# A change to a kernel

A Trainium2 kernel in Tile. Each change is traced through the code before it is run; then its result is given, and at the end why.

## The inputs

The reference program's inputs, by name, type and shape:

~~~text
x: float32 [16, 128, 256]
ctx_2048: float32 [16, 128, 256]
mask_BxS2_if1: int32 [16, 128]
L0_attn_W_to_kv: float32 [64, 256]
L0_attn_W_compress: float32 [32, 64]
L0_attn_ln_gamma: float32 [32]
L0_attn_ln_beta: float32 [32]
L0_attn_W_q_comp: float32 [32, 32]
L0_attn_W_kv_comp: float32 [64, 32]
L0_attn_W_comp2lat: float32 [64, 32]
L0_attn_W_out_res: float32 [256, 64]
L0_attn_b_out_res: float32 [256]
L0_xattn_w_q: float32 [256, 256]
L0_xattn_w_k: float32 [64, 256]
L0_xattn_w_v: float32 [64, 256]
L0_xattn_w_o: float32 [256, 256]
L0_xattn_b_o: float32 [256]
L0_ffn_gate_weight: float32 [32, 256]
L0_ffn_gate_up_proj: float32 [32, 192, 256]
L0_ffn_down_proj: float32 [32, 256, 96]
~~~

## The kernel

This version passes the check below.

~~~python
from contextlib import ExitStack
import numpy as np
import concourse.bass as bass
import concourse.tile as tile
from concourse import mybir
from concourse._compat import with_exitstack
F32 = mybir.dt.float32
I32 = mybir.dt.int32
AF = mybir.ActivationFunctionType
ALU = mybir.AluOpType
AX = mybir.AxisListType
PSUM = bass.MemoryType.PSUM
P = 128
B = 16
D = 256
KC = D // P
NG = 4
GB = B // NG
GT = GB * P
DC = 32
NH, NKV, HG, HD = 32, 8, 4, 8
NE, FF, TOPK = 32, 96, 8
THRESHOLD = 0.8
EPS = 1e-5
BIG = 3.0e38
EXPERT_PARTS = [slice(0, 4), slice(4, 12), slice(12, 22), slice(22, 32)]
C_COS, C_SIN, C_CAUSAL, C_IDENT, C_BM4, C_BM8, C_END = 0, 128, 256, 384, 512, 516, 520
@with_exitstack
def decoder_layer(
    ctx: ExitStack,
    tc: tile.TileContext,
    x: bass.AP,
    ctx_t: bass.AP,
    mask: bass.AP,
    w_kv: bass.AP,
    w_comp_t: bass.AP,
    ln_gb: bass.AP,
    w_qkv_t: bass.AP,
    w_c2l: bass.AP,
    w_res_t: bass.AP,
    b_res: bass.AP,
    xw_q_t: bass.AP,
    xw_k_t: bass.AP,
    xw_v_t: bass.AP,
    xw_o_t: bass.AP,
    xb_o: bass.AP,
    gate_t: bass.AP,
    w_gu_t: bass.AP,
    w_dn_t: bass.AP,
    table: bass.AP,
    out: bass.AP,
):
    nc = tc.nc
    const = ctx.enter_context(tc.tile_pool(name="const", bufs=1))
    small = ctx.enter_context(tc.tile_pool(name="small", bufs=4))
    work = ctx.enter_context(tc.tile_pool(name="work", bufs=2))
    tab = const.tile([P, C_END], F32, tag="tab", name="tab")
    nc.sync.dma_start(out=tab, in_=table)
    ident = tab[:, C_IDENT : C_IDENT + P]
    causal01 = tab[:, C_CAUSAL : C_CAUSAL + P]
    bm4 = tab[:, C_BM4 : C_BM4 + 4]
    bm8 = tab[:, C_BM8 : C_BM8 + 4]
    xres = const.tile([P, B, D], F32, tag="xres", name="xres")
    for g in range(NG):
        nc.sync.dma_start(
            out=xres[:, g * GB : (g + 1) * GB, :],
            in_=x[g * GT : (g + 1) * GT, :].rearrange("(b p) d -> p b d", p=P),
        )
    def load(shape, src, name, eng=nc.scalar):
        t = const.tile(shape, F32, tag=name, name=name)
        eng.dma_start(out=t, in_=src)
        return t
    wkv = load([64, D], w_kv, "wkv")
    wct = load([64, DC], w_comp_t, "wct")
    gb = load([P, 2], ln_gb, "gb")
    wqkv = load([P, 96], w_qkv_t, "wqkv")
    wc2l = load([64, P], w_c2l, "wc2l")
    wrt = load([64, D], w_res_t, "wrt")
    bres = load([P, D], b_res.partition_broadcast(P), "bres")
    xwq = load([P, KC, D], xw_q_t.rearrange("(c p) f -> p c f", p=P), "xwq")
    xwk = load([P, KC, D], xw_k_t.rearrange("(c p) f -> p c f", p=P), "xwk")
    xwv = load([P, KC, 64], xw_v_t.rearrange("(c p) f -> p c f", p=P), "xwv")
    xwo = load([P, KC, D], xw_o_t.rearrange("(c p) f -> p c f", p=P), "xwo")
    xbo = load([P, D], xb_o.partition_broadcast(P), "xbo")
    gate = load([P, KC, NE], gate_t.rearrange("(c p) f -> p c f", p=P), "gate")
    wgu = const.tile([P, KC, NE, 2 * FF], F32, tag="wgu", name="wgu")
    mhalf = const.tile([P, GB], F32, tag="mhalf", name="mhalf")
    nc.vector.memset(mhalf, -0.5)
    cmask = const.tile([P, P], F32, tag="cmask", name="cmask")
    nc.vector.tensor_scalar(cmask, causal01, -1.0e30, None, ALU.mult)
    xmask = const.tile([P, B, P], F32, tag="xmask", name="xmask")
    with tc.tile_pool(name="mload", bufs=1) as mp:
        mi = mp.tile([P, B, P], I32, name="mi")
        nc.scalar.dma_start(out=mi.rearrange("p b s -> p (b s)"), in_=mask.partition_broadcast(P))
        nc.vector.tensor_scalar(xmask, mi, 0, None, ALU.is_equal)
    nc.vector.tensor_tensor(
        xmask, xmask, causal01.unsqueeze(1).to_broadcast([P, B, P]), ALU.max
    )
    some = const.tile([P, B], F32, tag="some", name="some")
    nc.vector.tensor_reduce(some, xmask, AX.X, ALU.min)
    nc.vector.tensor_scalar(some, some, 1.0, None, ALU.is_lt)
    nc.vector.tensor_scalar(xmask, xmask, -BIG, None, ALU.mult)
    xn3t = const.tile([P, KC, B * P], F32, tag="xn3t", name="xn3t")
    comb = const.tile([P, B, NE], F32, tag="comb", name="comb")
    def rstd_of(var, name):
        ve = small.tile([P, GB], F32, tag="ve", name=f"ve_{name}")
        nc.vector.tensor_scalar(ve, var, EPS, None, ALU.add)
        rs = small.tile([P, GB], F32, tag="rs", name=f"rs_{name}")
        nc.gpsimd.tensor_tensor(rs, ve, mhalf, ALU.pow)
        return rs
    def normalise(dst, src, width, name):
        st = small.tile([P, GB, 6], F32, tag="st", name=f"st_{name}")
        mv = small.tile([P, GB, 2], F32, tag="mv", name=f"mv_{name}")
        for j in range(GB):
            nc.vector.bn_stats(st[:, j, :], src[:, j, :])
            nc.vector.bn_aggr(mv[:, j, :], st[:, j, :])
        rs = rstd_of(mv[:, :, 1], name)
        for j in range(GB):
            nc.vector.tensor_scalar(
                dst[:, j, :], src[:, j, :], mv[:, j, 0:1], rs[:, j : j + 1],
                ALU.subtract, ALU.mult,
            )
    def normalised_t(dst, g, ps_pool, name):
        xn = work.tile([P, GB, D], F32, tag="xn", bufs=1, name=f"xn_{name}")
        normalise(xn, xres[:, g * GB : (g + 1) * GB, :], D, name)
        for c in range(KC):
            tp = ps_pool.tile([P, GT], F32, tag="pt", name=f"tp_{name}_{c}")
            for j in range(GB):
                nc.tensor.transpose(
                    tp[:, j * P : (j + 1) * P], xn[:, j, c * P : (c + 1) * P], ident
                )
            if c == 0:
                nc.scalar.copy(dst[:, c, :], tp)
            else:
                nc.vector.tensor_copy(dst[:, c, :], tp)
    with ExitStack() as actx:
        apool = actx.enter_context(tc.tile_pool(name="apool", bufs=1))
        abuf = actx.enter_context(tc.tile_pool(name="abuf", bufs=2))
        pbuf = actx.enter_context(tc.tile_pool(name="pbuf", bufs=3))
        ps = actx.enter_context(tc.tile_pool(name="ps", bufs=2, space=PSUM))
        def softmax_t(s_ps, msk, rsum, name):
            st = pbuf.tile([P, 4, P], F32, tag="sm", name=f"sm_{name}")
            nc.vector.tensor_tensor(st, s_ps, msk.unsqueeze(1).to_broadcast([P, 4, P]), ALU.add)
            nm = small.tile([P, 4], F32, tag="nm", name=f"nm_{name}")
            nc.vector.tensor_reduce(nm, st, AX.X, ALU.max, negate=True)
            pr = pbuf.tile([P, 4, P], F32, tag="pr", name=f"pr_{name}")
            for j in range(4):
                nc.scalar.activation(
                    pr[:, j, :], st[:, j, :], AF.Exp,
                    bias=nm[:, j : j + 1], accum_out=rsum[:, j : j + 1],
                )
            tp = ps.tile([P, 4, P], F32, tag="pt", name=f"ptp_{name}")
            for j in range(4):
                nc.tensor.transpose(tp[:, j, :], pr[:, j, :], ident)
            pt = pbuf.tile([P, 4, P], F32, tag="pt", name=f"pt_{name}")
            nc.vector.tensor_copy(pt, tp)
            return pt
        wcc = apool.tile([P, KC, DC], F32, tag="wcc", name="wcc")
        for c in range(KC):
            wps = ps.tile([P, DC], F32, tag="mm", name=f"wcc_ps{c}")
            nc.tensor.matmul(wps, lhsT=wkv[:, c * P : (c + 1) * P], rhs=wct, start=True, stop=True)
            nc.scalar.copy(wcc[:, c, :], wps)
        wsum = apool.tile([64, D], F32, tag="wsum", name="wsum")
        nc.vector.tensor_tensor(wsum, wkv, wrt, ALU.add)
        wf = apool.tile([P, D], F32, tag="wf", name="wf")
        wf_ps = ps.tile([P, D], F32, tag="mm", name="wf_ps")
        nc.tensor.matmul(wf_ps, lhsT=wc2l, rhs=wsum, start=True, stop=True)
        nc.scalar.copy(wf, wf_ps)
        qs = DC ** -0.5
        wr = apool.tile([P, 5, DC], F32, tag="wr", name="wr")
        H2 = DC // 2
        nc.vector.tensor_scalar(wr[:, 0, :], wqkv[:, 0:DC], qs, None, ALU.mult)
        nc.vector.tensor_scalar(wr[:, 1, 0:H2], wqkv[:, H2:DC], -qs, None, ALU.mult)
        nc.vector.tensor_scalar(wr[:, 1, H2:DC], wqkv[:, 0:H2], qs, None, ALU.mult)
        nc.vector.tensor_copy(wr[:, 2, :], wqkv[:, DC : 2 * DC])
        nc.vector.tensor_scalar(wr[:, 3, 0:H2], wqkv[:, DC + H2 : 2 * DC], -1.0, None, ALU.mult)
        nc.vector.tensor_copy(wr[:, 3, H2:DC], wqkv[:, DC : DC + H2])
        nc.vector.tensor_copy(wr[:, 4, :], wqkv[:, 2 * DC : 3 * DC])
        wbd = apool.tile([P, 5, GB, DC], F32, tag="wbd", name="wbd")
        for i in range(5):
            nc.vector.tensor_tensor(
                wbd[:, i, :, :],
                wr[:, i, :].unsqueeze(1).to_broadcast([P, GB, DC]),
                bm4.unsqueeze(2).to_broadcast([P, GB, DC]),
                ALU.mult,
            )
        def latent_attention(g):
            b0 = g * GB
            xnt = abuf.tile([P, KC, GT], F32, tag="xnt", bufs=1, name=f"xnt_{g}")
            normalised_t(xnt, g, ps, f"a{g}")
            nc.gpsimd.tensor_tensor(
                xres[:, b0 : b0 + GB, :], xres[:, b0 : b0 + GB, :],
                bres.unsqueeze(1).to_broadcast([P, GB, D]), ALU.add,
            )
            c_ps = ps.tile([P, GB, DC], F32, tag="mm", name=f"c_ps_{g}")
            for j in range(GB):
                for c in range(KC):
                    nc.tensor.matmul(
                        c_ps[:, j, :], lhsT=xnt[:, c, j * P : (j + 1) * P], rhs=wcc[:, c, :],
                        start=(c == 0), stop=(c == KC - 1),
                    )
            c_sb = abuf.tile([P, GB, DC], F32, tag="c_sb", name=f"c_sb_{g}")
            nc.scalar.copy(c_sb, c_ps)
            cn = abuf.tile([P, GB, DC], F32, tag="cn", name=f"cn_{g}")
            normalise(cn, c_sb, DC, f"c{g}")
            ct_ps = ps.tile([P, P], F32, tag="mm", name=f"ct_ps_{g}")
            nc.tensor.transpose(ct_ps, cn.rearrange("p j d -> p (j d)"), ident)
            cht = abuf.tile([P, P], F32, tag="cht", name=f"cht_{g}")
            nc.vector.tensor_scalar(cht, ct_ps, gb[:, 0:1], gb[:, 1:2], ALU.mult, ALU.add)
            qk_ps = ps.tile([P, 4, P], F32, tag="s", name=f"qk_ps_{g}")
            for i in range(4):
                nc.tensor.matmul(
                    qk_ps[:, i, :], lhsT=wbd[:, i, :, :].rearrange("p j d -> p (j d)"), rhs=cht,
                    start=True, stop=True,
                )
            v_ps = ps.tile([P, P], F32, tag="mm", name=f"lv_ps_{g}")
            nc.tensor.matmul(
                v_ps, lhsT=cht, rhs=wbd[:, 4, :, :].rearrange("p j d -> p (j d)"),
                start=True, stop=True,
            )
            lv = abuf.tile([P, P], F32, tag="lv", name=f"lv_{g}")
            nc.scalar.copy(lv, v_ps)
            rot = abuf.tile([P, 4, P], F32, tag="rot", name=f"rot_{g}")
            for i in range(4):
                trig = tab[:, C_COS : C_COS + P] if i % 2 == 0 else tab[:, C_SIN : C_SIN + P]
                nc.vector.tensor_tensor(rot[:, i, :], qk_ps[:, i, :], trig, ALU.mult)
            lq = abuf.tile([P, 2, P], F32, tag="lq", name=f"lq_{g}")
            for i in range(2):
                nc.vector.tensor_tensor(
                    lq[:, i, :], rot[:, 2 * i, :], rot[:, 2 * i + 1, :], ALU.add
                )
            kbd = abuf.tile([P, GB, P], F32, tag="kbd", name=f"lkbd_{g}")
            nc.vector.tensor_tensor(
                kbd, lq[:, 1, :].unsqueeze(1).to_broadcast([P, GB, P]),
                bm4.unsqueeze(2).to_broadcast([P, GB, P]), ALU.mult,
            )
            s_ps = ps.tile([P, 4, P], F32, tag="s", name=f"ls_ps_{g}")
            nc.tensor.matmul(
                s_ps.rearrange("p j s -> p (j s)"), lhsT=lq[:, 0, :],
                rhs=kbd.rearrange("p j s -> p (j s)"), start=True, stop=True,
            )
            rsum = small.tile([P, GB], F32, tag="lrsum", name=f"lrsum_{g}")
            pt = softmax_t(s_ps, cmask, rsum, f"l{g}")
            o_ps = ps.tile([P, P], F32, tag="o", name=f"lo_ps_{g}")
            for j in range(GB):
                nc.tensor.matmul(
                    o_ps[j * DC : (j + 1) * DC, :], lhsT=lv[:, j * DC : (j + 1) * DC],
                    rhs=pt[:, j, :], start=True, stop=True,
                )
            rinv = small.tile([P, GB], F32, tag="lrinv", name=f"lrinv_{g}")
            nc.vector.reciprocal(rinv, rsum)
            rx = abuf.tile([P, GB, DC], F32, tag="lrx", name=f"lrx_{g}")
            nc.gpsimd.tensor_copy(rx, rinv.unsqueeze(2).to_broadcast([P, GB, DC]))
            rt_ps = ps.tile([P, P], F32, tag="mm", name=f"lrt_ps_{g}")
            nc.tensor.transpose(rt_ps, rx.rearrange("p j d -> p (j d)"), ident)
            rt = abuf.tile([P, P], F32, tag="lrt", name=f"lrt_{g}")
            nc.scalar.copy(rt, rt_ps)
            on = abuf.tile([P, P], F32, tag="lon", name=f"lon_{g}")
            nc.vector.tensor_tensor(on, o_ps, rt, ALU.mult)
            for j in range(GB):
                y_ps = ps.tile([P, D], F32, tag="mm", name=f"ly_ps_{g}_{j}")
                nc.tensor.matmul(
                    y_ps, lhsT=on[j * DC : (j + 1) * DC, :], rhs=wf[j * DC : (j + 1) * DC, :],
                    start=True, stop=True,
                )
                nc.vector.tensor_tensor(xres[:, b0 + j, :], y_ps, xres[:, b0 + j, :], ALU.add)
        NVB = 2
        vbd = [
            apool.tile([P, NKV, HG, HG * HD], F32, tag=f"vbd{i}", name=f"vbd{i}")
            for i in range(NVB)
        ]
        for t in vbd:
            nc.gpsimd.memset(t, 0.0)
        def cross_attention(g):
            b0 = g * GB
            ct = abuf.tile([P, KC, GT], F32, tag="ct", name=f"ct_{g}")
            nc.sync.dma_start(
                out=ct,
                in_=ctx_t[:, g * GT : (g + 1) * GT].rearrange("(c p) t -> p c t", p=P),
            )
            kt = abuf.tile([P, 2, GT], F32, tag="kt", name=f"kt_{g}")
            for h in range(2):
                k_ps = ps.tile([P, GT], F32, tag="mm", name=f"k_ps_{g}_{h}")
                for c in range(KC):
                    nc.tensor.matmul(
                        k_ps, lhsT=xwk[:, c, h * P : (h + 1) * P], rhs=ct[:, c, :],
                        start=(c == 0), stop=(c == KC - 1),
                    )
                nc.scalar.copy(kt[:, h, :], k_ps)
            xnt = abuf.tile([P, KC, GT], F32, tag="xnt", bufs=1, name=f"xnt2_{g}")
            normalised_t(xnt, g, ps, f"b{g}")
            nc.gpsimd.tensor_tensor(
                xres[:, b0 : b0 + GB, :], xres[:, b0 : b0 + GB, :],
                xbo.unsqueeze(1).to_broadcast([P, GB, D]), ALU.add,
            )
            qt = abuf.tile([P, 2, GT], F32, tag="qt", bufs=1, name=f"qt_{g}")
            for h in range(2):
                q_ps = ps.tile([P, GT], F32, tag="mm", name=f"q_ps_{g}_{h}")
                for c in range(KC):
                    nc.tensor.matmul(
                        q_ps, lhsT=xwq[:, c, h * P : (h + 1) * P], rhs=xnt[:, c, :],
                        start=(c == 0), stop=(c == KC - 1),
                    )
                nc.scalar.mul(qt[:, h, :], q_ps, HD ** -0.5)
            for j in range(GB):
                b = b0 + j
                tok = slice(j * P, (j + 1) * P)
                v_ps = ps.tile([P, NKV, HD], F32, tag="mm", name=f"v_ps_{b}")
                for c in range(KC):
                    nc.tensor.matmul(
                        v_ps.rearrange("p k d -> p (k d)"), lhsT=ct[:, c, tok], rhs=xwv[:, c, :],
                        start=(c == 0), stop=(c == KC - 1),
                    )
                v_sb = abuf.tile([P, NKV, HD], F32, tag="v_sb", name=f"v_sb_{b}")
                nc.scalar.copy(v_sb, v_ps)
                vb = vbd[b % NVB]
                for i in range(HG):
                    nc.gpsimd.tensor_copy(vb[:, :, i, i * HD : (i + 1) * HD], v_sb)
                kbd = abuf.tile([P, 2, HG, P], F32, tag="kbd", name=f"kbd_{b}")
                for h in range(2):
                    nc.gpsimd.tensor_tensor(
                        kbd[:, h, :, :],
                        kt[:, h, tok].unsqueeze(1).to_broadcast([P, HG, P]),
                        bm8.unsqueeze(2).to_broadcast([P, HG, P]), ALU.mult,
                    )
                rsum = small.tile([P, NH], F32, tag="rsum", name=f"rsum_{b}")
                o_ps = ps.tile([P, 2, P], F32, tag="o", name=f"o_ps_{b}")
                for k in range(NKV):
                    h, r = divmod(k, 4)
                    rows = slice(32 * r, 32 * r + 32)
                    s_ps = ps.tile([P, HG, P], F32, tag="s", name=f"s_ps_{b}_{k}")
                    nc.tensor.matmul(
                        s_ps.rearrange("p i s -> p (i s)"), lhsT=qt[rows, h, tok],
                        rhs=kbd[rows, h, :, :].rearrange("p i s -> p (i s)"),
                        start=True, stop=True,
                    )
                    pt = softmax_t(
                        s_ps, xmask[:, b, :], rsum[:, k * HG : (k + 1) * HG], f"x{b}_{k}"
                    )
                    for i in range(HG):
                        nc.tensor.matmul(
                            o_ps[rows, h, :], lhsT=vb[:, k, i, :], rhs=pt[:, i, :],
                            start=(i == 0), stop=(i == HG - 1),
                        )
                rinv = small.tile([P, NH], F32, tag="rinv", name=f"rinv_{b}")
                nc.vector.tensor_scalar(rinv, rsum, some[:, b : b + 1], None, ALU.mult)
                nc.vector.reciprocal(rinv, rinv)
                nc.vector.tensor_scalar(rinv, rinv, some[:, b : b + 1], None, ALU.mult)
                rx = abuf.tile([P, NH, HD], F32, tag="rx", name=f"rx_{b}")
                nc.gpsimd.tensor_copy(rx, rinv.unsqueeze(2).to_broadcast([P, NH, HD]))
                rt_ps = ps.tile([P, 2, P], F32, tag="mm", name=f"rt_ps_{b}")
                for h in range(2):
                    nc.tensor.transpose(
                        rt_ps[:, h, :],
                        rx[:, h * 16 : (h + 1) * 16, :].rearrange("p i d -> p (i d)"), ident,
                    )
                rt = abuf.tile([P, 2, P], F32, tag="rt", name=f"rt_{b}")
                nc.scalar.copy(rt, rt_ps)
                on = abuf.tile([P, 2, P], F32, tag="on", name=f"on_{b}")
                nc.vector.tensor_tensor(on, o_ps, rt, ALU.mult)
                y_ps = ps.tile([P, D], F32, tag="mm", name=f"y_ps_{b}")
                for h in range(2):
                    nc.tensor.matmul(
                        y_ps, lhsT=on[:, h, :], rhs=xwo[:, h, :], start=(h == 0), stop=(h == 1)
                    )
                nc.vector.tensor_tensor(xres[:, b, :], y_ps, xres[:, b, :], ALU.add)
        def route(g):
            b0 = g * GB
            normalised_t(xn3t[:, :, g * GT : (g + 1) * GT], g, ps, f"f{g}")
            l_ps = ps.tile([P, GB, NE], F32, tag="mm", name=f"l_ps_{g}")
            for j in range(GB):
                for c in range(KC):
                    nc.tensor.matmul(
                        l_ps[:, j, :], lhsT=xn3t[:, c, (b0 + j) * P : (b0 + j + 1) * P],
                        rhs=gate[:, c, :], start=(c == 0), stop=(c == KC - 1),
                    )
            lw = small.tile([P, GB, NE + TOPK], F32, tag="lw", name=f"lw_{g}")
            nc.gpsimd.memset(lw, -BIG)
            nc.vector.tensor_copy(lw[:, :, 0:NE], l_ps)
            top = small.tile([P, GB, TOPK], F32, tag="top", name=f"top_{g}")
            for j in range(GB):
                nc.vector.max(top[:, j, :], lw[:, j, 0:NE])
            ex = small.tile([P, GB, NE + TOPK], F32, tag="ex", name=f"ex_{g}")
            nc.vector.tensor_tensor(
                ex[:, :, 0:NE], lw[:, :, 0:NE], top[:, :, 0:1].to_broadcast([P, GB, NE]),
                ALU.subtract,
            )
            nc.vector.tensor_tensor(
                ex[:, :, NE:], top, top[:, :, 0:1].to_broadcast([P, GB, TOPK]), ALU.subtract
            )
            nc.scalar.activation(ex, ex, AF.Exp)
            s8 = small.tile([P, GB], F32, tag="s8", name=f"s8_{g}")
            nc.vector.tensor_reduce(s8, ex[:, :, NE:], AX.X, ALU.add)
            nc.vector.reciprocal(s8, s8)
            cum = small.tile([P, GB, TOPK], F32, tag="cum", name=f"cum_{g}")
            nc.vector.tensor_tensor(
                cum, ex[:, :, NE:], s8.unsqueeze(2).to_broadcast([P, GB, TOPK]), ALU.mult
            )
            for k in range(1, TOPK):
                nc.vector.tensor_tensor(
                    cum[:, :, k : k + 1], cum[:, :, k : k + 1], cum[:, :, k - 1 : k], ALU.add
                )
            act = small.tile([P, GB, TOPK], F32, tag="act", name=f"act_{g}")
            nc.vector.memset(act, 1.0)
            nc.vector.tensor_scalar(
                act[:, :, 1:TOPK], cum[:, :, 0 : TOPK - 1], THRESHOLD, None, ALU.is_lt
            )
            rep = small.tile([P, GB, TOPK], F32, tag="rep", name=f"rep_{g}")
            nc.vector.tensor_tensor(rep, top, act, ALU.mult)
            nc.vector.tensor_scalar(act, act, BIG, -BIG, ALU.mult, ALU.add)
            nc.vector.tensor_tensor(rep, rep, act, ALU.add)
            left = small.tile([P, GB, NE + TOPK], F32, tag="left", name=f"left_{g}")
            for j in range(GB):
                nc.vector.match_replace(left[:, j, :], rep[:, j, :], lw[:, j, :], -3.2e38)
            kept = small.tile([P, GB, NE], F32, tag="kept", name=f"kept_{g}")
            nc.vector.tensor_tensor(kept, left[:, :, 0:NE], lw[:, :, 0:NE], ALU.not_equal)
            nc.vector.tensor_tensor(kept, kept, ex[:, :, 0:NE], ALU.mult)
            sk = small.tile([P, GB], F32, tag="sk", name=f"sk_{g}")
            nc.vector.tensor_reduce(sk, kept, AX.X, ALU.add)
            nc.vector.reciprocal(sk, sk)
            nc.vector.tensor_tensor(
                comb[:, b0 : b0 + GB, :], kept, sk.unsqueeze(2).to_broadcast([P, GB, NE]),
                ALU.mult,
            )
        latent_attention(0)
        for es in EXPERT_PARTS:
            nc.sync.dma_start(
                out=wgu[:, :, es, :], in_=w_gu_t[:, es, :].rearrange("(c p) e f -> p c e f", p=P)
            )
        for g in range(NG):
            cross_attention(g)
            if g + 1 < NG:
                latent_attention(g + 1)
            route(g)
    with tc.tile_pool(name="wdn", bufs=1) as wdp, tc.tile_pool(
        name="hbuf", bufs=3
    ) as hbuf, tc.tile_pool(name="ps_gu", bufs=4, space=PSUM) as ps_gu, tc.tile_pool(
        name="ps_dn", bufs=4, space=PSUM
    ) as ps_dn:
        wdn = wdp.tile([FF, NE, D], F32, tag="wdn", name="wdn")
        for es in EXPERT_PARTS:
            nc.sync.dma_start(out=wdn[:, es, :], in_=w_dn_t[:, es, :])
        def up(g, e):
            halves = []
            for half in range(2):
                t = ps_gu.tile([FF, GT], F32, tag="gu", name=f"gu_{g}_{e}_{half}")
                for c in range(KC):
                    nc.tensor.matmul(
                        t, lhsT=wgu[:, c, e, half * FF : (half + 1) * FF],
                        rhs=xn3t[:, c, g * GT : (g + 1) * GT],
                        start=(c == 0), stop=(c == KC - 1),
                    )
                halves.append(t)
            sg = hbuf.tile([FF, GT], F32, tag="sg", name=f"sg_{g}_{e}")
            nc.scalar.activation(sg, halves[0], AF.Silu)
            ht = hbuf.tile([FF, GT], F32, tag="ht", name=f"ht_{g}_{e}")
            nc.vector.tensor_tensor(ht, halves[1], sg, ALU.mult)
            return ht
        def down(g, e, ht):
            for j in range(GB):
                b = g * GB + j
                d_ps = ps_dn.tile([P, D], F32, tag="dn", name=f"dn_{g}_{e}_{j}")
                nc.tensor.matmul(
                    d_ps, lhsT=ht[:, j * P : (j + 1) * P], rhs=wdn[:, e, :], start=True, stop=True
                )
                nc.vector.scalar_tensor_tensor(
                    xres[:, b, :], d_ps, comb[:, b, e : e + 1], xres[:, b, :],
                    ALU.mult, ALU.add,
                )
        before = None
        for g in range(NG):
            for e in range(NE):
                ht = up(g, e)
                if before is not None:
                    down(*before)
                    if before[1] == NE - 1:
                        store(nc, out, xres, before[0])
                before = (g, e, ht)
        down(*before)
        store(nc, out, xres, NG - 1)
def store(nc, out, xres, g):
    nc.sync.dma_start(
        out=out[g * GT : (g + 1) * GT, :].rearrange("(b p) d -> p b d", p=P),
        in_=xres[:, g * GB : (g + 1) * GB, :],
    )
def constants():
    inv = np.float32(1.0) / np.power(
        np.float32(10000.0), np.arange(0, DC, 2, dtype=np.float32) / np.float32(DC)
    )
    freqs = np.arange(P, dtype=np.float32)[None, :] * inv.astype(np.float32)[:, None]
    freqs = np.tile(np.concatenate([freqs, freqs], axis=0), (GB, 1))
    p = np.arange(P)
    t = np.zeros((P, C_END), np.float32)
    t[:, C_COS : C_COS + P] = np.cos(freqs)
    t[:, C_SIN : C_SIN + P] = np.sin(freqs)
    t[:, C_CAUSAL : C_CAUSAL + P] = p[None, :] > p[:, None]
    t[:, C_IDENT : C_IDENT + P] = np.eye(P)
    t[:, C_BM4 : C_BM4 + 4] = (p // DC)[:, None] == np.arange(4)[None, :]
    t[:, C_BM8 : C_BM8 + 4] = ((p // HD) % HG)[:, None] == np.arange(4)[None, :]
    return t
def kernel(**inputs):
    import concourse.bacc as bacc
    from concourse.bass_utils import run_bass_kernel_spmd as run
    a = {k: np.asarray(v) for k, v in inputs.items()}
    w_k = a["L0_xattn_w_k"].reshape(NKV, 1, HD, D)
    w_k = np.broadcast_to(w_k, (NKV, HG, HD, D)).reshape(D, D)
    arrays = {
        "x": a["x"].reshape(B * P, D),
        "ctx_t": a["ctx_2048"].reshape(B * P, D).T,
        "mask": a["mask_BxS2_if1"].reshape(B * P),
        "w_kv": a["L0_attn_W_to_kv"],
        "w_comp_t": a["L0_attn_W_compress"].T,
        "ln_gb": np.tile(np.stack([a["L0_attn_ln_gamma"], a["L0_attn_ln_beta"]], 1), (GB, 1)),
        "w_qkv_t": np.tile(
            np.concatenate([a["L0_attn_W_q_comp"], a["L0_attn_W_kv_comp"]], 0).T, (GB, 1)
        ),
        "w_c2l": np.tile(a["L0_attn_W_comp2lat"], (1, GB)),
        "w_res_t": a["L0_attn_W_out_res"].T,
        "b_res": a["L0_attn_b_out_res"],
        "xw_q_t": a["L0_xattn_w_q"].T,
        "xw_k_t": w_k.T,
        "xw_v_t": a["L0_xattn_w_v"].T,
        "xw_o_t": a["L0_xattn_w_o"].T,
        "xb_o": a["L0_xattn_b_o"],
        "gate_t": a["L0_ffn_gate_weight"].T,
        "w_gu_t": a["L0_ffn_gate_up_proj"].transpose(2, 0, 1),
        "w_dn_t": a["L0_ffn_down_proj"].transpose(2, 0, 1),
        "table": constants(),
    }
    arrays = {f"in_{k}": np.ascontiguousarray(v) for k, v in arrays.items()}
    nc = bacc.Bacc("TRN2", target_bir_lowering=False, num_devices=1)
    args = [
        nc.dram_tensor(k, v.shape, mybir.dt.from_np(v.dtype), kind="ExternalInput").ap()
        for k, v in arrays.items()
    ]
    args.append(nc.dram_tensor("out", (B * P, D), F32, kind="ExternalOutput").ap())
    with tile.TileContext(nc) as tc:
        decoder_layer(tc, *args)
    r = run(nc, [arrays], core_ids=[0])
    return r.results[0]["out"].reshape(B, P, D)
~~~

## The check

Each version is built for the chip and then run in the instruction-level simulator with its race detector on. The run must end, and the outputs must be finite and agree with the reference within bounds. A version can fail by a data race, a semaphore race, a deadlock, NaN or inf, wrong values, a read of memory that it has not written, or a refusal by the build. The simulator fills memory that was never written with NaN and refuses most reads of bytes that still belong to an earlier tile. Tile gives a tile its slot at its first write; tiles of one tag take their slots in the order in which the code first writes them, while other ready work may be reordered; a deadlock over slots is found when the kernel is built.

## Change 1, to the kernel above

~~~diff
--- before.py
+++ after.py
@@ -10,6 +10,7 @@
 ALU = mybir.AluOpType
 AX = mybir.AxisListType
 PSUM = bass.MemoryType.PSUM
+DRAM = bass.MemoryType.DRAM
 P = 128
 B = 16
 D = 256
@@ -24,7 +25,16 @@
 EPS = 1e-5
 BIG = 3.0e38
 EXPERT_PARTS = [slice(0, 4), slice(4, 12), slice(12, 22), slice(22, 32)]
-C_COS, C_SIN, C_CAUSAL, C_IDENT, C_BM4, C_BM8, C_END = 0, 128, 256, 384, 512, 516, 520
+CAP = B * P
+ROWS = NE * CAP
+RW = 292
+R_TOK, R_SHARE = D, D + 1
+NX = B * P * TOPK // P
+CHUNK = 8
+NACC = 3
+C_COS, C_SIN, C_CAUSAL, C_IDENT, C_BM4, C_BM8 = 0, 128, 256, 384, 512, 516
+C_TRI, C_ONE, C_SEL, C_IOTA, C_EB = 520, 648, 776, 1288, 1416
+C_TRI32, C_JROW, C_CAND, C_P, C_JX, C_J1, C_P1, C_END = 1448, 1480, 1496, 1500, 1501, 1502, 1503, 1504
 @with_exitstack
 def decoder_layer(
     ctx: ExitStack,
@@ -48,6 +58,7 @@
     w_gu_t: bass.AP,
     w_dn_t: bass.AP,
     table: bass.AP,
+    numbers: bass.AP,
     out: bass.AP,
 ):
     nc = tc.nc
@@ -66,8 +77,8 @@
             out=xres[:, g * GB : (g + 1) * GB, :],
             in_=x[g * GT : (g + 1) * GT, :].rearrange("(b p) d -> p b d", p=P),
         )
-    def load(shape, src, name, eng=nc.scalar):
-        t = const.tile(shape, F32, tag=name, name=name)
+    def load(shape, src, name, eng=nc.scalar, dtype=F32):
+        t = const.tile(shape, dtype, tag=name, name=name)
         eng.dma_start(out=t, in_=src)
         return t
     wkv = load([64, D], w_kv, "wkv")
@@ -100,8 +111,19 @@
     nc.vector.tensor_reduce(some, xmask, AX.X, ALU.min)
     nc.vector.tensor_scalar(some, some, 1.0, None, ALU.is_lt)
     nc.vector.tensor_scalar(xmask, xmask, -BIG, None, ALU.mult)
-    xn3t = const.tile([P, KC, B * P], F32, tag="xn3t", name="xn3t")
-    comb = const.tile([P, B, NE], F32, tag="comb", name="comb")
+    num = load([P, B], numbers, "num", dtype=I32)
+    dram = ctx.enter_context(tc.tile_pool(name="dram", bufs=1, space=DRAM))
+    xs = dram.tile([ROWS, RW], F32, tag="xs", name="xs")
+    acc = [dram.tile([B * P, D], F32, tag=f"acc{i}", name=f"acc{i}") for i in range(NACC)]
+    zero = const.tile([P, RW], F32, tag="zero", name="zero")
+    nc.vector.memset(zero, 0.0)
+    for e in range(NE):
+        nc.sync.dma_start(out=xs[e * CAP : e * CAP + P, :], in_=zero)
+    for a in acc:
+        for b in range(B):
+            nc.sync.dma_start(out=a[b * P : (b + 1) * P, :], in_=zero[:, 0:D])
+    before = const.tile([P, NE], F32, tag="before", name="before")
+    nc.vector.memset(before, 0.0)
     def rstd_of(var, name):
         ve = small.tile([P, GB], F32, tag="ve", name=f"ve_{name}")
         nc.vector.tensor_scalar(ve, var, EPS, None, ALU.add)
@@ -120,8 +142,9 @@
                 dst[:, j, :], src[:, j, :], mv[:, j, 0:1], rs[:, j : j + 1],
                 ALU.subtract, ALU.mult,
             )
-    def normalised_t(dst, g, ps_pool, name):
-        xn = work.tile([P, GB, D], F32, tag="xn", bufs=1, name=f"xn_{name}")
+    def normalised_t(dst, g, ps_pool, name, xn=None):
+        if xn is None:
+            xn = work.tile([P, GB, D], F32, tag="xn", bufs=1, name=f"xn_{name}")
         normalise(xn, xres[:, g * GB : (g + 1) * GB, :], D, name)
         for c in range(KC):
             tp = ps_pool.tile([P, GT], F32, tag="pt", name=f"tp_{name}_{c}")
@@ -366,12 +389,18 @@
                 nc.vector.tensor_tensor(xres[:, b, :], y_ps, xres[:, b, :], ALU.add)
         def route(g):
             b0 = g * GB
-            normalised_t(xn3t[:, :, g * GT : (g + 1) * GT], g, ps, f"f{g}")
+            row = work.tile([P, GB, RW], F32, tag="row", name=f"row_{g}")
+            xn3t = abuf.tile([P, KC, GT], F32, tag="xnt", bufs=1, name=f"xn3t_{g}")
+            normalised_t(xn3t, g, ps, f"f{g}", xn=row[:, :, 0:D])
+            nc.vector.memset(row[:, :, R_SHARE + NE :], 0.0)
+            nc.vector.tensor_copy(
+                row[:, :, R_TOK].bitcast(I32), num[:, b0 : b0 + GB]
+            )
             l_ps = ps.tile([P, GB, NE], F32, tag="mm", name=f"l_ps_{g}")
             for j in range(GB):
                 for c in range(KC):
                     nc.tensor.matmul(
-                        l_ps[:, j, :], lhsT=xn3t[:, c, (b0 + j) * P : (b0 + j + 1) * P],
+                        l_ps[:, j, :], lhsT=xn3t[:, c, j * P : (j + 1) * P],
                         rhs=gate[:, c, :], start=(c == 0), stop=(c == KC - 1),
                     )
             lw = small.tile([P, GB, NE + TOPK], F32, tag="lw", name=f"lw_{g}")
@@ -414,14 +443,48 @@
                 nc.vector.match_replace(left[:, j, :], rep[:, j, :], lw[:, j, :], -3.2e38)
             kept = small.tile([P, GB, NE], F32, tag="kept", name=f"kept_{g}")
             nc.vector.tensor_tensor(kept, left[:, :, 0:NE], lw[:, :, 0:NE], ALU.not_equal)
+            base = small.tile([P, GB, NE], F32, tag="base", name=f"base_{g}")
+            for j in range(GB):
+                nc.vector.tensor_copy(base[:, j, :], before)
+                nc.vector.tensor_tensor(before, before, kept[:, j, :], ALU.add)
+            r_ps = ps.tile([P, GB, NE], F32, tag="mm", name=f"r_ps_{g}")
+            r_all = r_ps.rearrange("p j e -> p (j e)")
+            nc.tensor.matmul(
+                r_all, lhsT=tab[:, C_TRI : C_TRI + P], rhs=kept.rearrange("p j e -> p (j e)"),
+                start=True, stop=False,
+            )
+            nc.tensor.matmul(
+                r_all, lhsT=tab[:, C_ONE : C_ONE + P], rhs=base.rearrange("p j e -> p (j e)"),
+                start=False, stop=True,
+            )
+            dst = small.tile([P, GB, NE], F32, tag="dst", name=f"dst_{g}")
+            nc.vector.tensor_tensor(
+                dst, tab[:, C_EB : C_EB + NE].unsqueeze(1).to_broadcast([P, GB, NE]), r_ps,
+                ALU.subtract,
+            )
+            nc.vector.tensor_tensor(dst, dst, kept, ALU.mult)
+            d8 = small.tile([P, GB, TOPK], F32, tag="d8", name=f"d8_{g}")
+            for j in range(GB):
+                nc.vector.max(d8[:, j, :], dst[:, j, :])
+            di = small.tile([P, GB, TOPK], I32, tag="di", name=f"di_{g}")
+            nc.vector.tensor_scalar(di, d8, -1.0, float(ROWS), ALU.mult, ALU.add)
             nc.vector.tensor_tensor(kept, kept, ex[:, :, 0:NE], ALU.mult)
             sk = small.tile([P, GB], F32, tag="sk", name=f"sk_{g}")
             nc.vector.tensor_reduce(sk, kept, AX.X, ALU.add)
             nc.vector.reciprocal(sk, sk)
             nc.vector.tensor_tensor(
-                comb[:, b0 : b0 + GB, :], kept, sk.unsqueeze(2).to_broadcast([P, GB, NE]),
-                ALU.mult,
-            )
+                row[:, :, R_SHARE : R_SHARE + NE], kept,
+                sk.unsqueeze(2).to_broadcast([P, GB, NE]), ALU.mult,
+            )
+            for j in range(GB):
+                for k in range(TOPK):
+                    sent = nc.gpsimd.indirect_dma_start(
+                        out=xs, out_offset=bass.IndirectOffsetOnAxis(ap=di[:, j, k : k + 1], axis=0),
+                        in_=row[:, j, :], in_offset=None,
+                        bounds_check=ROWS - 1, oob_is_err=False,
+                    )
+                    tc.declare_no_dep(sent.ins, group="sent", reason="rows are distinct")
+                    tc.add_to_no_dep_group("sent", sent.ins)
         latent_attention(0)
         for es in EXPERT_PARTS:
             nc.sync.dma_start(
@@ -432,52 +495,149 @@
             if g + 1 < NG:
                 latent_attention(g + 1)
             route(g)
-    with tc.tile_pool(name="wdn", bufs=1) as wdp, tc.tile_pool(
-        name="hbuf", bufs=3
-    ) as hbuf, tc.tile_pool(name="ps_gu", bufs=4, space=PSUM) as ps_gu, tc.tile_pool(
-        name="ps_dn", bufs=4, space=PSUM
-    ) as ps_dn:
-        wdn = wdp.tile([FF, NE, D], F32, tag="wdn", name="wdn")
-        for es in EXPERT_PARTS:
-            nc.sync.dma_start(out=wdn[:, es, :], in_=w_dn_t[:, es, :])
-        def up(g, e):
-            halves = []
-            for half in range(2):
-                t = ps_gu.tile([FF, GT], F32, tag="gu", name=f"gu_{g}_{e}_{half}")
-                for c in range(KC):
-                    nc.tensor.matmul(
-                        t, lhsT=wgu[:, c, e, half * FF : (half + 1) * FF],
-                        rhs=xn3t[:, c, g * GT : (g + 1) * GT],
-                        start=(c == 0), stop=(c == KC - 1),
-                    )
-                halves.append(t)
-            sg = hbuf.tile([FF, GT], F32, tag="sg", name=f"sg_{g}_{e}")
-            nc.scalar.activation(sg, halves[0], AF.Silu)
-            ht = hbuf.tile([FF, GT], F32, tag="ht", name=f"ht_{g}_{e}")
-            nc.vector.tensor_tensor(ht, halves[1], sg, ALU.mult)
-            return ht
-        def down(g, e, ht):
-            for j in range(GB):
-                b = g * GB + j
-                d_ps = ps_dn.tile([P, D], F32, tag="dn", name=f"dn_{g}_{e}_{j}")
-                nc.tensor.matmul(
-                    d_ps, lhsT=ht[:, j * P : (j + 1) * P], rhs=wdn[:, e, :], start=True, stop=True
-                )
-                nc.vector.scalar_tensor_tensor(
-                    xres[:, b, :], d_ps, comb[:, b, e : e + 1], xres[:, b, :],
-                    ALU.mult, ALU.add,
-                )
-        before = None
-        for g in range(NG):
-            for e in range(NE):
-                ht = up(g, e)
-                if before is not None:
-                    down(*before)
-                    if before[1] == NE - 1:
-                        store(nc, out, xres, before[0])
-                before = (g, e, ht)
-        down(*before)
-        store(nc, out, xres, NG - 1)
+    wdp = ctx.enter_context(tc.tile_pool(name="wdn", bufs=1))
+    hbuf = ctx.enter_context(tc.tile_pool(name="hbuf", bufs=4))
+    pp = ctx.enter_context(tc.tile_pool(name="pp", bufs=2, space=PSUM))
+    wdn = wdp.tile([FF, NE * D], F32, tag="wdn", name="wdn")
+    for es in EXPERT_PARTS:
+        nc.sync.dma_start(
+            out=wdn[:, es.start * D : es.stop * D].rearrange("p (e d) -> p e d", d=D),
+            in_=w_dn_t[:, es, :],
+        )
+    ones = tab[:, C_ONE : C_ONE + P]
+    pcol = tab[:, C_P : C_P + 1]
+    valid = wdp.tile([P, NE + NX], I32, tag="valid", name="valid")
+    n_ps = pp.tile([P, NE], F32, tag="x", name="n_ps")
+    nc.tensor.matmul(n_ps, lhsT=ones, rhs=before, start=True, stop=True)
+    nc.vector.tensor_scalar(valid[:, 0:NE], n_ps, pcol, None, ALU.is_gt)
+    c_ps = pp.tile([NE, 1], F32, tag="g", name="c_ps")
+    nc.tensor.matmul(c_ps, lhsT=before, rhs=ones[:, 0:1], start=True, stop=True)
+    np2 = wdp.tile([NE, 2], F32, tag="np2", name="np2")
+    nc.vector.tensor_copy(np2[:, 0:1], c_ps)
+    more = wdp.tile([NE, 16], F32, tag="more", name="more")
+    nc.vector.tensor_scalar(
+        more[:, 1:16], tab[0:NE, C_JROW + 1 : C_JROW + 16], np2[:, 0:1], None, ALU.is_lt
+    )
+    xt = wdp.tile([NE, 1], F32, tag="xt", name="xt")
+    nc.vector.tensor_reduce(xt, more[:, 1:16], AX.X, ALU.add)
+    t_ps = pp.tile([NE, 2], F32, tag="h", name="t_ps")
+    nc.tensor.matmul(
+        t_ps[:, 0:1], lhsT=tab[0:NE, C_TRI32 : C_TRI32 + NE], rhs=xt, start=True, stop=True
+    )
+    nc.tensor.matmul(t_ps[:, 1:2], lhsT=tab[0:NE, C_ONE : C_ONE + NE], rhs=xt, start=True, stop=True)
+    nc.vector.tensor_copy(np2[:, 1:2], t_ps[:, 0:1])
+    total = wdp.tile([NE, 1], I32, tag="total", name="total")
+    nc.vector.tensor_copy(total, t_ps[:, 1:2])
+    q_ps = pp.tile([P, 4, 2], F32, tag="y", name="q_ps")
+    for q in range(4):
+        nc.tensor.matmul(
+            q_ps[:, q, :], lhsT=tab[0:NE, C_SEL + q * P : C_SEL + (q + 1) * P], rhs=np2,
+            start=True, stop=True,
+        )
+    nq = wdp.tile([P, 4, 2], F32, tag="nq", name="nq")
+    nc.vector.tensor_copy(nq, q_ps)
+    pos = wdp.tile([P, 4], F32, tag="pos", name="pos")
+    nc.vector.tensor_scalar(
+        pos, nq[:, :, 0], tab[:, C_JX : C_JX + 1], 9999.0, ALU.is_le, ALU.mult
+    )
+    nc.vector.tensor_tensor(pos, pos, nq[:, :, 1], ALU.add)
+    nc.vector.tensor_scalar(pos, pos, tab[:, C_J1 : C_J1 + 1], None, ALU.add)
+    low = wdp.tile([P, 4], F32, tag="low", name="low")
+    nc.vector.tensor_scalar(low, nq[:, :, 0], -1.0, tab[:, C_JX : C_JX + 1], ALU.mult, ALU.add)
+    nc.vector.tensor_scalar(low, low, float(P), 0.0, ALU.add, ALU.max)
+    row0 = wdp.tile([P, 4], F32, tag="row0", name="row0")
+    nc.vector.tensor_tensor(row0, tab[:, C_CAND : C_CAND + 4], low, ALU.subtract)
+    hot = wdp.tile([P, 4, NX], F32, tag="hot", name="hot")
+    for q in range(4):
+        nc.vector.tensor_scalar(
+            hot[:, q, :], tab[:, C_IOTA : C_IOTA + NX], pos[:, q : q + 1], None, ALU.is_equal
+        )
+    rb = wdp.tile([P, 4, P], F32, tag="rb", name="rb")
+    nc.vector.tensor_scalar(
+        rb, low.unsqueeze(2).to_broadcast([P, 4, P]), -1.0, float(P), ALU.mult, ALU.add
+    )
+    v_ps = pp.tile([P, NX], F32, tag="x", name="v_ps")
+    for q in range(4):
+        nc.tensor.matmul(v_ps, lhsT=rb[:, q, :], rhs=hot[:, q, :], start=(q == 0), stop=(q == 3))
+    nc.vector.tensor_scalar(valid[:, NE:], v_ps, tab[:, C_P1 : C_P1 + 1], None, ALU.is_gt)
+    w_ps = pp.tile([1, NX], F32, tag="g", name="w_ps")
+    for q in range(4):
+        nc.tensor.matmul(
+            w_ps, lhsT=row0[:, q : q + 1], rhs=hot[:, q, :],
+            start=(q == 0), stop=(q == 3),
+        )
+    lrow = wdp.tile([1, NX], I32, tag="lrow", name="lrow")
+    nc.vector.tensor_copy(lrow, w_ps)
+    lexp = wdp.tile([1, NX], I32, tag="lexp", name="lexp")
+    nc.vector.tensor_scalar(lexp, lrow, 11, None, ALU.logical_shift_right)
+    slot = wdp.tile([P, NE + NX], I32, tag="slot", name="slot")
+    nc.gpsimd.memset(slot, B * P)
+    wgu_flat = wgu.rearrange("p c e f -> p (c e f)")
+    def expert_tile(i, row0, e_pe, e_dve):
+        xt_ = hbuf.tile([P, RW], F32, tag="xt", bufs=6, name=f"xt_{i}")
+        nc.sync.dma_start(out=xt_, in_=xs[bass.ds(row0, P), :])
+        x_ps = pp.tile([P, KC, P], F32, tag="x", name=f"x_ps_{i}")
+        for c in range(KC):
+            nc.tensor.transpose(x_ps[:, c, :], xt_[:, c * P : (c + 1) * P], ident)
+        xT = hbuf.tile([P, KC, P], F32, tag="xT", name=f"xT_{i}")
+        nc.scalar.copy(xT, x_ps)
+        g_ps = pp.tile([P, 2 * FF], F32, tag="g", name=f"g_ps_{i}")
+        for c in range(KC):
+            nc.tensor.matmul(
+                g_ps, lhsT=xT[:, c, :],
+                rhs=wgu_flat[:, bass.ds(e_pe * (2 * FF) + c * NE * 2 * FF, 2 * FF)],
+                start=(c == 0), stop=(c == KC - 1),
+            )
+        sg = hbuf.tile([P, FF], F32, tag="sg", name=f"sg_{i}")
+        nc.scalar.activation(sg, g_ps[:, 0:FF], AF.Silu)
+        h = hbuf.tile([P, FF], F32, tag="h", name=f"h_{i}")
+        nc.vector.tensor_tensor(h, g_ps[:, FF:], sg, ALU.mult)
+        h_ps = pp.tile([FF, P], F32, tag="h", name=f"h_ps_{i}")
+        nc.tensor.transpose(h_ps, h, ident)
+        hT = hbuf.tile([FF, P], F32, tag="hT", name=f"hT_{i}")
+        nc.vector.tensor_copy(hT, h_ps)
+        y_ps = pp.tile([P, D], F32, tag="y", name=f"y_ps_{i}")
+        nc.tensor.matmul(
+            y_ps, lhsT=hT, rhs=wdn[:, bass.ds(e_pe * D, D)], start=True, stop=True
+        )
+        y = hbuf.tile([P, D], F32, tag="yo", name=f"y_{i}")
+        nc.vector.tensor_scalar(
+            y, y_ps, xt_[:, bass.ds(e_dve + R_SHARE, 1)], None, ALU.mult
+        )
+        nc.vector.copy_predicated(
+            slot[:, i : i + 1], valid[:, i : i + 1], xt_[:, R_TOK : R_TOK + 1].bitcast(I32)
+        )
+        nc.gpsimd.indirect_dma_start(
+            out=acc[i % NACC],
+            out_offset=bass.IndirectOffsetOnAxis(ap=slot[:, i : i + 1], axis=0),
+            in_=y, in_offset=None, bounds_check=B * P - 1, oob_is_err=False,
+            compute_op=ALU.add,
+        )
+    for e in range(NE):
+        expert_tile(e, e * CAP, e, e)
+    n_more = nc.values_load(total[0:1, 0:1], min_val=0, max_val=NX)
+    def chunk(c):
+        if c == NX // CHUNK:
+            return
+        with tc.If(n_more > c * CHUNK):
+            for i in range(c * CHUNK, (c + 1) * CHUNK):
+                row0 = nc.sync.value_load(lrow[0:1, i : i + 1], min_val=0, max_val=ROWS - P)
+                e_pe = nc.tensor.value_load(lexp[0:1, i : i + 1], min_val=0, max_val=NE - 1)
+                e_dve = nc.vector.value_load(lexp[0:1, i : i + 1], min_val=0, max_val=NE - 1)
+                expert_tile(NE + i, row0, e_pe, e_dve)
+            chunk(c + 1)
+    chunk(0)
+    for g in range(NG):
+        part = hbuf.tile([P, NACC, GB, D], F32, tag="part", bufs=2, name=f"part_{g}")
+        for k in range(NACC):
+            nc.sync.dma_start(
+                out=part[:, k, :, :],
+                in_=acc[k][g * GT : (g + 1) * GT, :].rearrange("(b p) d -> p b d", p=P),
+            )
+        xg = xres[:, g * GB : (g + 1) * GB, :]
+        for k in range(NACC):
+            nc.vector.tensor_tensor(xg, xg, part[:, k, :, :], ALU.add)
+        store(nc, out, xres, g)
 def store(nc, out, xres, g):
     nc.sync.dma_start(
         out=out[g * GT : (g + 1) * GT, :].rearrange("(b p) d -> p b d", p=P),
@@ -497,6 +657,20 @@
     t[:, C_IDENT : C_IDENT + P] = np.eye(P)
     t[:, C_BM4 : C_BM4 + 4] = (p // DC)[:, None] == np.arange(4)[None, :]
     t[:, C_BM8 : C_BM8 + 4] = ((p // HD) % HG)[:, None] == np.arange(4)[None, :]
+    e, q, j = np.arange(NE), np.arange(4), np.arange(16)
+    t[:, C_TRI : C_TRI + P] = p[:, None] < p[None, :]
+    t[:, C_ONE : C_ONE + P] = 1.0
+    for k in q:
+        t[:NE, C_SEL + k * P : C_SEL + (k + 1) * P] = e[:, None] == (8 * k + p // 16)[None, :]
+    t[:, C_IOTA : C_IOTA + P] = p[None, :]
+    t[:, C_EB : C_EB + NE] = (ROWS - e * CAP)[None, :]
+    t[:NE, C_TRI32 : C_TRI32 + NE] = e[:, None] < e[None, :]
+    t[:, C_JROW : C_JROW + 16] = (P * j)[None, :]
+    t[:, C_CAND : C_CAND + 4] = P * ((P * q)[None, :] + p[:, None])
+    t[:, C_P] = p
+    t[:, C_JX] = np.where(p % 16 == 0, 1.0e6, P * (p % 16))
+    t[:, C_J1] = p % 16 - 1
+    t[:, C_P1] = P - 1 - p
     return t
 def kernel(**inputs):
     import concourse.bacc as bacc
@@ -526,6 +700,7 @@
         "w_gu_t": a["L0_ffn_gate_up_proj"].transpose(2, 0, 1),
         "w_dn_t": a["L0_ffn_down_proj"].transpose(2, 0, 1),
         "table": constants(),
+        "numbers": (np.arange(B)[None, :] * P + np.arange(P)[:, None]).astype(np.int32),
     }
     arrays = {f"in_{k}": np.ascontiguousarray(v) for k, v in arrays.items()}
     nc = bacc.Bacc("TRN2", target_bir_lowering=False, num_devices=1)
~~~

### Trace

1. The hunks in order.
 - Constants: new column offsets, `CAP=2048`, `ROWS=65536`, `RW=292`, `NX=128`, `CHUNK=8`, `NACC=3`.
 - Signature: `numbers` between `table` and `out`; `load` gains `dtype`.
 - `xn3t` and `comb` leave `const`; `num`, `zero`, `before`, DRAM `xs` and three DRAM `acc` arrive, with zeroing DMAs.
 - `normalised_t` accepts `xn`.
 - `route`: `row` (work, 2 slots), `xn3t` under tag `xnt`, `base`, ranks in PSUM tag `mm`, then `dst`, `d8`, `di` and 32 scatters per group.
 - The dense expert phase goes; a tile list, `expert_tile`, nested `If` chunks and a final sum replace it.
 - `constants()` fills the new columns; the host adds `numbers`.

2. Table columns. 520+128=648, +128=776, +512=1288, +128=1416, +32=1448, +32=1480, +16=1496, +4=1500, then four single columns to 1504. Nothing overlaps, and each column has a writer. `numbers[p,b] = b*128+p` matches the `(b p)` layout of `x`. Argument order agrees with `arrays`.

3. Attention-phase SBUF is close to the limit, so it is added in bytes, padded to 32.
 - `const`: tab 6016, xres 16384, wgu 49152, xmask 8192, weights and biases from wkv through gate 12064, and mhalf, cmask, some, num, zero, before 32+512+64+64+1184+128. Sum 93792.
 - `small`: 4832 per set, times 4 = 19328.
 - `work`: 4096 + 2*4672 = 13440.
 - `apool` 13696, `abuf` 52736, `pbuf` 18432.
 - Total 211424, against about 208 KiB. It fits with about 1,400 to spare.

4. Expert-phase SBUF. 93792+19328+13440 = 126560. `wdp`: 32768 for wdn and about 6720 for the rest. `hbuf`: xt 6*1184=7104, xT 4096, sg 1536, h 1536, hT 2048, yo 4096, part 2*12288=24576, sum 44992. Total about 211040, which fits. PSUM: tags x, g, h, y with two slots each give 8 banks, and the attention pool closed earlier.

5. Is every byte of `row` written before a scatter? `normalise` writes 0..255, the bitcast copy writes 256, the share product writes 257..288, and `row[:, :, R_SHARE + NE :]` writes 289..291. That makes all 292.

6. Are ranks unique? For block j, `base` copies `before` and then `before` adds `kept`. The product with `C_TRI` (`p[:, None] < p[None, :]`) counts earlier tokens in the block; `C_ONE` with `base` counts all tokens of earlier blocks. At g=0, j=0 base is zero; at g=3, j=3 it holds 15 blocks. `kept` is still 0/1 here, because its product with `ex` comes after. The first matmul has start=True and the second does not, on the same columns, so they accumulate.

7. Destinations. `dst = ROWS - e*2048 - rank`, at least 1 (e=31, rank 2047), times kept. `max` picks eight; `di = ROWS - d8` is the row, and an unused place gives 65536, above `bounds_check=ROWS - 1`, so it is skipped. All integers stay below 2^24, exact in fp32.

8. `declare_no_dep` removes edges among the 128 scatters. Could that hide a true conflict? Their rows are distinct by step 6, so no data order is needed between them. The zeroing DMAs are not in group "sent", so the scatter that meets them keeps its edge. Loads in `expert_tile` are not members either. How the builder stores several unordered writers is not in the printed lines; this stays as residual risk.

9. Does a load read unwritten rows of `xs`? Static tile e reads `e*CAP .. +128`, zeroed by `xs[e * CAP : e * CAP + P, :]`. For n=300: j=1 has low=max(128-300+128,0)=0, rows 128..255. j=2 has low=256+128-300=84, rows 172..299, all below n. An extra window needs n>128, so it never starts below zero. Rows past the count are never touched beyond the first 128.

10. Is the work list right? `xt` counts 128j<n for j=1..15, thus 2 for n=300. `C_TRI32` gives the exclusive prefix. Partition p of quarter q is expert 8q+p//16, j=p%16, and `C_CAND=128*(128q+p)` equals 2048e+128j. `pos` = prefix + j-1, with 9999 added when n<=128j. For j=0 `C_JX=1e6` always excludes it; its large finite `low` meets only zeros in `hot`. Extras number at most 16384/128=128, so `NX` holds them.

11. Validity. v = 128-low, test v > 127-p, meaning p>=low. With low=84 rows 256..299 are new and rows 172..255 are masked, so none is added twice. For a list entry past the total v=0: p=127 compares 0>0, false. Such a tile reads row 0 of expert 0 with `slot` still 2048, out of bounds for `B*P - 1`. Static tiles use n>p. `slot` is filled by the memset before `copy_predicated`.

12. Registers. `lrow` reaches at most 31*2048+1920=65408, exactly `ROWS - P`. `lexp` shifts by 11, giving e, since row0 stays inside the expert's 2048 rows. `wgu_flat` offset is e*192 + c*6144, the layout of (c e f). The share column is 257+e. The pointer scalar at a register offset is an unusual operand, yet it is one [P,1] fp32 SBUF address; the Trainium skill does not say it is barred.

13. Accumulation. The Trainium skill's DMA page warns that repeated destination rows in one accumulating scatter lose additions, and that two accumulates on the same bytes need a semaphore wait. Within a tile, all tokens belong to one expert and differ. Tiles i and i+3 share `acc[i % 3]`; no no-dep declaration is made there, so the tracked write-write order holds. The issue is from GpSimd, as the same page requires for accumulate. Zeroing of each `acc` precedes as a tracked write.

14. Operands of the phase. FF=96 rows for hT and wdn agree. No GpSimd instruction touches PSUM: the memset is SBUF and the y scaling is on VectorE. `t_ps` and `q_ps` write separate columns of complete groups, so clearing written-bits loses nothing. `more` column 0 is never read. `np2` has both columns before the `C_SEL` matmuls.

15. Slots. Tag `xnt` has one slot: cross(0), latent(1), route(0), cross(1) write it in that order, and each tile's last reader depends on nothing later. `row_2` waits for row_0's scatters, which need `di` and `row_0` itself. In the expert loop xt has six slots, and a tile's last readers are its own scaling and predicated copy. Nested `chunk` recursion ends at c==16; every conditional body uses only slots released by earlier tiles. No cycle appears.

16. Final sum. `part` loads all three accumulators after the tracked adds, and xres takes them group by group before `store`. Skipped chunks leave zero contributions. The expert sum equals the dense one, since shares outside `kept` were zero.

17. Weighing. No certain fault appears. The riskiest new access is the load of `xs` after scatters freed from mutual order; `tc.declare_no_dep(sent.ins, group="sent", ...)` names only the scatters, so the load likely keeps its waits. Remaining risks are builder treatment of that group, register-offset scalars, and the thin space margin. The forecast is a pass.

Verdict before the run: it passes the check (chance of passing: 72 in 100).

### Result

The version passed the check. It also gave the right result on a Trainium2 chip.

## Why change 1 passed

A near version produced NaN or inf:

~~~text
NonfiniteError: xs_119 has 37084 nan elements, 99.21875%
~~~

From that version to this one (the hunks that bear on the fault; one other is left out):

~~~diff
--- before.py
+++ after.py
@@ -116,9 +116,11 @@
     xs = dram.tile([ROWS, RW], F32, tag="xs", name="xs")
     acc = [dram.tile([B * P, D], F32, tag=f"acc{i}", name=f"acc{i}") for i in range(NACC)]
-    zero = const.tile([P, D], F32, tag="zero", name="zero")
+    zero = const.tile([P, RW], F32, tag="zero", name="zero")
     nc.vector.memset(zero, 0.0)
+    for e in range(NE):
+        nc.sync.dma_start(out=xs[e * CAP : e * CAP + P, :], in_=zero)
     for a in acc:
         for b in range(B):
-            nc.sync.dma_start(out=a[b * P : (b + 1) * P, :], in_=zero)
+            nc.sync.dma_start(out=a[b * P : (b + 1) * P, :], in_=zero[:, 0:D])
     before = const.tile([P, NE], F32, tag="before", name="before")
     nc.vector.memset(before, 0.0)
@@ -541,6 +543,9 @@
     nc.vector.tensor_tensor(pos, pos, nq[:, :, 1], ALU.add)
     nc.vector.tensor_scalar(pos, pos, tab[:, C_J1 : C_J1 + 1], None, ALU.add)
-    rem = wdp.tile([P, 4], F32, tag="rem", name="rem")
-    nc.vector.tensor_scalar(rem, nq[:, :, 0], tab[:, C_JX : C_JX + 1], None, ALU.subtract)
+    low = wdp.tile([P, 4], F32, tag="low", name="low")
+    nc.vector.tensor_scalar(low, nq[:, :, 0], -1.0, tab[:, C_JX : C_JX + 1], ALU.mult, ALU.add)
+    nc.vector.tensor_scalar(low, low, float(P), 0.0, ALU.add, ALU.max)
+    row0 = wdp.tile([P, 4], F32, tag="row0", name="row0")
+    nc.vector.tensor_tensor(row0, tab[:, C_CAND : C_CAND + 4], low, ALU.subtract)
     hot = wdp.tile([P, 4, NX], F32, tag="hot", name="hot")
     for q in range(4):
@@ -549,17 +554,19 @@
         )
     rb = wdp.tile([P, 4, P], F32, tag="rb", name="rb")
-    nc.vector.tensor_copy(rb, rem.unsqueeze(2).to_broadcast([P, 4, P]))
+    nc.vector.tensor_scalar(
+        rb, low.unsqueeze(2).to_broadcast([P, 4, P]), -1.0, float(P), ALU.mult, ALU.add
+    )
     v_ps = pp.tile([P, NX], F32, tag="x", name="v_ps")
     for q in range(4):
         nc.tensor.matmul(v_ps, lhsT=rb[:, q, :], rhs=hot[:, q, :], start=(q == 0), stop=(q == 3))
-    nc.vector.tensor_scalar(valid[:, NE:], v_ps, pcol, None, ALU.is_gt)
+    nc.vector.tensor_scalar(valid[:, NE:], v_ps, tab[:, C_P1 : C_P1 + 1], None, ALU.is_gt)
     w_ps = pp.tile([1, NX], F32, tag="g", name="w_ps")
     for q in range(4):
         nc.tensor.matmul(
-            w_ps, lhsT=tab[:, C_CAND + q : C_CAND + q + 1], rhs=hot[:, q, :],
+            w_ps, lhsT=row0[:, q : q + 1], rhs=hot[:, q, :],
             start=(q == 0), stop=(q == 3),
         )
     lrow = wdp.tile([1, NX], I32, tag="lrow", name="lrow")
-    nc.vector.tensor_scalar(lrow, w_ps, float(P), None, ALU.mult)
+    nc.vector.tensor_copy(lrow, w_ps)
     lexp = wdp.tile([1, NX], I32, tag="lexp", name="lexp")
     nc.vector.tensor_scalar(lexp, lrow, 11, None, ALU.logical_shift_right)
@@ -660,8 +667,9 @@
     t[:NE, C_TRI32 : C_TRI32 + NE] = e[:, None] < e[None, :]
     t[:, C_JROW : C_JROW + 16] = (P * j)[None, :]
-    t[:, C_CAND : C_CAND + 4] = (P * q)[None, :] + p[:, None]
+    t[:, C_CAND : C_CAND + 4] = P * ((P * q)[None, :] + p[:, None])
     t[:, C_P] = p
     t[:, C_JX] = np.where(p % 16 == 0, 1.0e6, P * (p % 16))
     t[:, C_J1] = p % 16 - 1
+    t[:, C_P1] = P - 1 - p
     return t
 def kernel(**inputs):
~~~

The delicate place is `xs[bass.ds(row0, P), :]`: every tile loads 128 whole rows, while the scatters write only rows that were routed. Code and harness decide it: never-written memory reads as NaN, and `valid` acts only later, at the token number, so it cannot excuse the load.

Two groups of lines keep it right. `nc.sync.dma_start(out=xs[e * CAP : e * CAP + P, :], in_=zero)` fills each expert's first 128 rows, which the static tile reads even with fewer tokens. For a later window that runs past the expert's count, `low` pulls it back through `ALU.subtract` into `row0`, so it ends at the last written row; for a full window `low` is 0. With 300 tokens, the window at 256 becomes 172..299, and `C_P1` masks the 84 rows already handled.

The near version had neither: no zeroing of `xs`, and `lrow` came straight from `C_CAND` times 128. Its message fits: a load of 128 by 292 is 37376 elements, and 37084 is 127 times 292, so one row was written and 127 were not. Whether that load was a static tile of an expert with one token, or a later window holding one, the message does not say. What the near version would do on a chip was not run.

The trace in hindsight. The forecast was right. Step 9 decided it, by pairing the zeroed first 128 rows with the shifted window; step 11 showed that the overlap is not added twice. The byte totals, the table offsets, the 65408 limit and the 84-row shift were recounted and hold. Steps 8, 13 and 15 rested partly on unseen builder behaviour: how the "sent" group keeps its edges to zeroing and loads, how accumulates into one `acc` are ordered, and how slots behave inside nested `If` blocks. On the paths that ran, the result shows no fault from these or from the register-offset scalar; the build settles the margin of about 1,400 bytes.

To carry over. When a dense pass becomes scattered rows read back in fixed-size windows, check that every row of the first, partial and last window is written before the load, since a mask applied afterwards does not cover it.
